# A change to a kernel

A Trainium2 kernel in Tile. Each change is traced through the code before it is run; then its result is given, and at the end why.

## The inputs

The reference program's inputs, by name, type and shape:

~~~text
x: float32 [32, 128, 128]
cond_1024: float32 [32, 128]
L0_cond_weight: float32 [128, 128]
L0_attn_W_qkv: float32 [128, 3072]
L0_attn_W_out: float32 [1024, 128]
L0_cond2_W_f: float32 [128, 128]
L0_cond2_b_f: float32 [128]
L0_cond2_W_i: float32 [128, 128]
L0_cond2_b_i: float32 [128]
L0_cond2_W_h: float32 [128, 128]
L0_cond2_b_h: float32 [128]
L0_ffn_cn_w1: float32 [128, 128]
L0_ffn_cn_b1: float32 [128]
L0_ffn_cn_w2: float32 [128, 64]
L0_ffn_cn_b2: float32 [64]
L0_ffn_cn_w3: float32 [64, 32]
L0_ffn_cn_b3: float32 [32]
L0_ffn_cn_w4: float32 [32, 1]
L0_ffn_cn_b4: float32 [1]
L0_ffn_gc_w1: float32 [128, 64]
L0_ffn_gc_b1: float32 [64]
L0_ffn_gc_w2: float32 [64, 32]
L0_ffn_gc_b2: float32 [32]
L0_ffn_gc_w3: float32 [32, 1]
L0_ffn_gc_b3: float32 [1]
L0_ffn_adaptive_range: float32 [1]
L1_cond_gate_w: float32 [384, 4]
L1_cond_gate_b: float32 [4]
L1_cond_time_w: float32 [128, 8]
L1_cond_time_b: float32 [8]
L1_cond_ew1: float32 [4, 128, 512]
L1_cond_eb1: float32 [4, 512]
L1_cond_ew2: float32 [4, 512, 128]
L1_cond_eb2: float32 [4, 128]
L1_cond_sw1: float32 [128, 512]
L1_cond_sb1: float32 [512]
L1_cond_sw2: float32 [512, 128]
L1_cond_sb2: float32 [128]
L1_attn_Wq: float32 [128, 128]
L1_attn_bq: float32 [128]
L1_attn_Wk: float32 [128, 128]
L1_attn_bk: float32 [128]
L1_attn_Wv: float32 [128, 128]
L1_attn_bv: float32 [128]
L1_attn_gamma: float32 [128]
L1_attn_beta: float32 [128]
L1_cond2_base_layer: float32 [128, 128]
L1_cond2_w1: float32 [128, 128]
L1_cond2_b1: float32 [128]
L1_cond2_w2: float32 [128, 2048]
L1_cond2_b2: float32 [2048]
L1_cond2_ln_g: float32 [128]
L1_cond2_ln_b: float32 [128]
L1_ffn_slot_init: float32 [64, 128]
L1_ffn_w1: float32 [256, 64]
L1_ffn_b1: float32 [64]
L1_ffn_w2: float32 [64, 64]
L1_ffn_b2: float32 [64]
L1_ffn_tau: float32 [1]
L1_ffn_Wih: float32 [384, 128]
L1_ffn_Whh: float32 [384, 128]
L1_ffn_bih: float32 [384]
L1_ffn_bhh: float32 [384]
L1_ffn_wq: float32 [128, 32]
L1_ffn_bq: float32 [32]
L1_ffn_wk: float32 [128, 32]
L1_ffn_bk: float32 [32]
L1_ffn_wv: float32 [128, 128]
L1_ffn_bv: float32 [128]
L1_ffn_ln_g: float32 [128]
L1_ffn_ln_b: float32 [128]
L1_ffn_wvp: float32 [128, 128]
L1_ffn_bvp: float32 [128]
L1_ffn_wo: float32 [128, 128]
L1_ffn_bo: float32 [128]
~~~

## The kernel

This version passes the check below. Parts that the changes do not touch are left out, as marked.

~~~python
import math
from contextlib import ExitStack
import numpy as np
import concourse.bacc as bacc
import concourse.bass as bass
import concourse.tile as tile
from concourse import mybir
from concourse.bass_utils import run_bass_kernel_spmd
F32 = mybir.dt.float32
BF16 = mybir.dt.bfloat16
U32 = mybir.dt.uint32
I32 = mybir.dt.int32
AF = mybir.ActivationFunctionType
ALU = mybir.AluOpType
AX = mybir.AxisListType
P = 128
B = 32
S = 128
D = 128
NT = B * S
CB = 4
CH = CB * S
NCH = NT // CH
NEG = -1e30
IMM = -3.0e38
LH = S // 3
def _rows(a):
    a = np.asarray(a)
    out = np.zeros((P, a.shape[1]), np.float32)
    out[: a.shape[0]] = a
    return out
def _col(v):
    v = np.asarray(v)
    return v.reshape(v.shape[0], 1)
def _rep(v, n=P):
    v = np.asarray(v).reshape(1, -1)
    return np.broadcast_to(v, (n, v.shape[1]))
def _const_causal():
    q, k = np.arange(P)[:, None], np.arange(P)[None, :]
    return np.where(k <= q, 0.0, NEG).astype(np.float32)
def _const_twist():
    t = np.zeros((P, P), np.float32)
    for j in range(P):
        t[(j + 64) % P, j] = 1.0 if j < 32 or j >= 96 else -1.0
    return t
def _const_headmask():
    p, j = np.arange(P)[:, None] % 32 // 8, np.arange(4)[None, :]
    return np.where(p == j, 1.0 / math.sqrt(8.0), 0.0).astype(np.float32)
def _const_rankmask():
    p, j = np.arange(P)[:, None] // 8 % 4, np.arange(4)[None, :]
    return (p == j).astype(np.float32)
def _const_reset():
    r = np.ones((P, CH), np.float32)
    r[:, ::S] = 0.0
    return r
def _const_before():
    e, j = np.arange(4)[:, None], np.arange(4)[None, :]
    return np.broadcast_to((j < e).astype(np.float32).reshape(1, 16), (2 * CB, 16))
EW = 512 + 512 + 4 + 1 + S
# ... lines 60 to 72 left out
def _packs(i):
# ... lines 74 to 78 left out
    base = [
        ("ident", np.eye(P, dtype=np.float32)),
        ("causal", _const_causal()),
        ("cond_w", g("L0_cond_weight")),
        ("condT", cond.T),
# ... lines 84 to 92 left out
        ("cn_b2", _col(np.tile(n0("cn_b2"), 2))),
        ("cn_b3", _col(np.tile(n0("cn_b3"), 2))),
# ... lines 95 to 109 left out
        ("f_b1", _col(np.tile(f("b1"), 2))),
# ... lines 111 to 127 left out
    mix = [
# ... lines 129 to 134 left out
        ("cn_w3", np.tile(n0("cn_w3"), (2, 1))),
        ("cn_w4", np.tile(np.broadcast_to(n0("cn_w4"), (32, P)), (2, 1))),
# ... lines 137 to 163 left out
    ffn = [
        ("f_w1a", f("w1")[:D]),
        ("f_w1b", np.tile(f("w1")[D:], (1, 2))),
        ("f_w2", np.tile(f("w2"), (2, 1))),
        ("f_slotT", f("slot_init").T),
        ("f_wih", f("Wih").T),
        ("f_whh", f("Whh").T),
        ("f_wq", f("wq")),
        ("f_wk", f("wk")),
        ("f_wv", f("wv")),
        ("f_wvpT", f("wvp").T),
        ("f_wo", f("wo")),
        ("f_b2", _rep(f("b2"))),
        ("f_bv", _rep(f("bv"))),
        ("f_bo", _rep(f("bo"))),
    ]
    expert = [("expert", _expert_rows(c))]
    return {"expert": expert, "base": base, "attn0": attn0, "attn0o": attn0o, "mix": mix, "moe": moe, "attn1": attn1, "ffn": ffn, "lowr": lowr}
class Staggered:
    def __init__(self, *lags):
        self.lags, self.items, self.t = lags, [], 0
    def push(self, *stages):
        self.items.append(stages)
        self._step()
    def older(self, *stages):
        self.items.append(stages)
        self._stages(range(1, len(self.lags)))
    def newest(self):
        self._stages(range(1))
        self.t += 1
    def _stages(self, ks):
        for k in ks:
            n = self.t - self.lags[k]
            if 0 <= n < len(self.items) and k < len(self.items[n]) and self.items[n][k]:
                self.items[n][k]()
    def _step(self):
        self._stages(range(len(self.lags)))
        self.t += 1
    def flush(self):
        for _ in range(max(self.lags)):
            self._step()
def program(ctx, tc, out, xT, packs, where):
    nc = tc.nc
    pinned = []
    class Pinned:
        def __init__(self, engine, pinned):
            self.engine, self.pinned = engine, pinned
        def __getattr__(self, name):
            f = getattr(self.engine, name)
            def call(*args, **kwargs):
                ins = f(*args, **kwargs)
                return tc.keep_in_program_order(ins) if self.pinned else ins
            return call
    pinned_g = []
    V, T, G, A = Pinned(nc.vector, pinned), Pinned(nc.tensor, pinned), Pinned(nc.gpsimd, pinned_g), nc.scalar
    wpool = ctx.enter_context(tc.tile_pool(name="weights", bufs=1))
    psum = ctx.enter_context(tc.tile_pool(name="psum", bufs=1, space=bass.MemoryType.PSUM))
    small = ctx.enter_context(tc.tile_pool(name="small", bufs=1))
    loaded = {}
    def load(name, pool, eng):
        ap = packs[name]
        t = pool.tile([P, ap.shape[1]], F32, tag="w_" + name, name="w_" + name, bufs=1)
        n = ap.shape[1]
        step = 2048
        for c0 in range(0, n, step):
            c1 = min(n, c0 + step)
            eng.dma_start(t[:, c0:c1], ap[:, c0:c1])
        loaded[name] = t
    def w(name):
        pack, rows, c0, n = where[name]
        return loaded[pack][:rows, c0 : c0 + n]
    RING = "AABBBCCC"
    turn = {"all": 0, "scores": 0}
    short = []
    def bank(tag):
        return psum.tile([P, 512], F32, tag="ps" + tag, name="ps", bufs=RING.count(tag))
    def ps():
        if short:
            return bank("C")
        turn["all"] += 1
        return bank(RING[(turn["all"] - 1) % 8])
    def ps_scores():
        turn["scores"] += 1
        return bank(RING[(turn["scores"] - 1) % 5])
    def mm(out_, lhsT, rhs, start=True, stop=True):
        T.matmul(out_, lhsT=lhsT, rhs=rhs, start=start, stop=stop)
    def inner(ap, n):
        return ap.unsqueeze(2).to_broadcast([ap.shape[0], ap.shape[1], n])
    def outer(ap, n):
        return ap.unsqueeze(1).to_broadcast([ap.shape[0], n, ap.shape[1]])
    def tt(eng, out_, a, b, op):
        eng.tensor_tensor(out_, a, b, op)
    X = wpool.tile([P, NT], F32, tag="X", name="X")
    load("base", wpool, nc.sync)
    for g in range(NCH):
        (nc.sync if g % 2 else nc.scalar).dma_start(X[:, bass.ts(g, CH)], xT[:, bass.ts(g, CH)])
    def col(g):
        return X[:, bass.ts(g, CH)]
    def b3(ap):
        return ap.rearrange("p (b s) -> p b s", s=S)
    def halves(ap):
        return ap.rearrange("p (u t) -> p u t", u=2)
    ident = w("ident")
    ones = w("ones")
    causal = w("causal")
    condT = w("condT")
    def stile(shape, name):
        return small.tile(shape, F32, tag=name, name=name)
    def rstd_of(var, shape, name, eps):
        t = stile(shape, name)
        V.tensor_scalar(t, var, eps, None, ALU.add)
        A.activation(t, t, AF.Sqrt)
        V.reciprocal(t, t)
        return t
# ... lines 278 to 295 left out
    T.transpose(p_ae[:, :B], ae, ident[:B, :B])
    V.tensor_scalar(aeT, p_ae[:, :B], w("a_ln_g"), w("a_ln_b"), ALU.mult, ALU.add)
    def act(*args, **kwargs):
        return tc.keep_in_program_order(A.activation(*args, **kwargs))
    silu_c = stile([P, B], "silu_c")
    mpool = ctx.enter_context(tc.tile_pool(name="mixs", bufs=2))
    left, right = ExitStack(), ExitStack()
    apool = left.enter_context(tc.tile_pool(name="a0", bufs=2))
    tpool = ctx.enter_context(tc.tile_pool(name="t2", bufs=2, side="right"))
    qpool = right.enter_context(tc.tile_pool(name="a0q", bufs=2, side="right"))
    load("attn0", qpool, nc.gpsimd)
    load("attn0o", apool, nc.gpsimd)
    load("mix", wpool, nc.sync)
    load("moe", wpool, nc.sync)
    load("attn1", wpool, nc.sync)
    load("ffn", wpool, nc.sync)
    load("lowr", qpool, nc.sync)
    w_qkv, w_out = w("w_qkv"), w("w_out")
    twice16 = wpool.tile([P, 2, P], BF16, tag="twice16", name="twice16")
    for u in range(2):
        V.tensor_copy(halves(twice16[:, u, :]), outer(ident[:, bass.ts(u, 64)], 2))
    bars16 = wpool.tile([P, P], BF16, tag="bars16", name="bars16")
    V.tensor_scalar(bars16, ident, NEG, None, ALU.mult)
    causal16 = qpool.tile([P, 3, 64], BF16, tag="causal16", name="causal16", bufs=1)
    V.memset(causal16[:, 0], 0.0)
    V.tensor_copy(causal16[:, 1:3], outer(causal[:, 0:64], 2))
    zeros = wpool.tile([P, S], F32, tag="zeros", name="zeros")
    G.memset(zeros, 0.0)
    def const(name, src, scale):
        t = stile([P, 1], name)
        V.tensor_scalar(t, src, scale, None, ALU.mult)
        return t
    hb3 = const("hb3", w("gc_b3"), 0.5)
    hb4 = const("hb4", w("cn_b4"), 0.5)
    ar7 = const("ar7", w("arange"), 0.7)
    ar3 = const("ar3", w("arange"), 0.3)
    hTs, qks, vs, oTs = {}, {}, {}, {}
    def modulated(g):
        bs = slice(g * CB, (g + 1) * CB)
        xs = qpool.tile([P, CH], F32, tag="xs", name="xs", bufs=1)
        tt(G, b3(xs), b3(col(g)), inner(ysT[:, bs], S), ALU.mult)
        p = ps()
        mm(p, w("cond_w"), xs)
        hTs[g] = qpool.tile([P, CH], F32, tag="hT", name="hT")
        tt(V, b3(hTs[g]), b3(p), inner(dT[:, bs], S), ALU.mult)
    def projections(h):
        g, u = h // 2, h % 2
        qks[h], vs[h] = {}, {}
        def qk(i):
            c0 = (4 * u + i // 2) * P + (i % 2) * 1024
            p = ps()
            mm(p, w_qkv[:, c0 : c0 + P], hTs[g])
            t = qpool.tile([P, CH], F32, tag="qk", name="qk", bufs=16)
            act(t, p, AF.Copy, scale=1.0 if i % 2 else 0.125)
            qks[h][i] = t
        def vv(b):
            c0 = 2048 + u * 512
            p = ps()
            mm(p, hTs[g][:, bass.ts(b, S)], w_qkv[:, c0 : c0 + 512])
            t = apool.tile([P, 8, 64], F32, tag="v", name="v", bufs=8)
            act(t, p.rearrange("p (h d) -> p h d", d=64), AF.Copy)
            o = apool.tile([P, 4, 64], F32, tag="vo", name="vo", bufs=8)
            nc.sync.dma_start(o[64:P], t[0:64, 4:8])
            vs[h][b] = t, o
        return [lambda i=i: qk(i) for i in range(8)] + [lambda b=b: vv(b) for b in range(4)]
    def unit(h, b):
        g = h // 2
        cs = bass.ts(b, S)
        q2 = slice(b * S, b * S + 64), slice(b * S + 64, b * S + S)
        at = {}
        if b == 0:
            oTs[h] = apool.tile([P, 4, CH], F32, tag="oT", name="oT")
        def scores():
            two = [ps()[:, 0 : 3 * S].rearrange("p (c k) -> p c k", k=192) for par in range(2)]
            for par in range(2):
                mm(two[par], twice16[:, 0, :], outer(causal16.rearrange("p u k -> p (u k)"), 2), stop=False)
            for late in (1, 0):
                for slot in range(2):
                    for k in range(4):
                        par, side = k % 2, (k // 2 + k) % 2
                        r = slice(64 * par, 64 * par + 64)
                        i = 2 * slot + side
                        o = two[par][64 * side : 64 * side + 64, slot, slice(0, S) if late else slice(S, 192)]
                        mm(o, qks[h][2 * i][r, q2[late]], qks[h][2 * i + 1][r, cs if late else q2[0]], start=False, stop=not late and slot == 1)
            s = apool.tile([P, 6, S], F32, tag="s_sb", name="s_sb", bufs=5)
            m6 = apool.tile([P, 2, 2, 3], F32, tag="s_max6", name="s_max6", bufs=5)
            nm = apool.tile([P, 2, 2], F32, tag="s_max", name="s_max", bufs=5)
            for par in range(2):
                V.tensor_reduce(m6[:, par], two[par].rearrange("p c (n k) -> p c n k", k=64), AX.X, ALU.max, negate=True)
                tt(V, nm[:, par], m6[:, par, :, 0], m6[:, par, :, 1], ALU.min)
                tt(V, s[:, 4:6, bass.ts(par, 64)], two[par][:, :, S:192], inner(m6[:, par, :, 2], 64), ALU.add)
                for slot in range(2):
                    act(s[:, 2 * par + slot], two[par][:, slot, 0:S], AF.Exp, bias=nm[:, par, slot : slot + 1])
            act(s[:, 4:6], s[:, 4:6], AF.Exp)
            sm = apool.tile([P, 8], F32, tag="s_sum", name="s_sum", bufs=5)
            late, early = s[:, 0:4], s[:, 4:6].rearrange("p c (n k) -> p (c n) k", k=64)
            if h == 2 * NCH - 1 and b >= CB - 2:
                V.tensor_reduce(sm[:, 0:4], late, AX.X, ALU.add)
                V.tensor_reduce(sm[:, 4:8], early, AX.X, ALU.add)
                V.reciprocal(sm, sm)
                tt(V, late, late, inner(sm[:, 0:4], S), ALU.mult)
                tt(G, early, early, inner(sm[:, 4:8], 64), ALU.mult)
            else:
                half = apool.tile([P, 4, 64], F32, tag="s_half", name="s_half")
                tt(G, half, late[:, :, 0:64], late[:, :, 64:128], ALU.add)
                part = apool.tile([P, 8, 32], F32, tag="s_part", name="s_part")
                tt(G, part[:, 0:4], half[:, :, 0:32], half[:, :, 32:64], ALU.add)
                tt(G, part[:, 4:8], early[:, :, 0:32], early[:, :, 32:64], ALU.add)
                V.tensor_reduce(sm, part, AX.X, ALU.add)
                V.reciprocal(sm, sm)
                tt(G, late, late, inner(sm[:, 0:4], S), ALU.mult)
                tt(G, early, early, inner(sm[:, 4:8], 64), ALU.mult)
            at["s"] = s
        def turned():
            pT = apool.tile([P, 6, S], F32, tag="pT", name="pT", bufs=3)
            p = ps()
            for i in range(4):
                T.transpose(p[:, bass.ts(i, S)], at["s"][:, i, :], ident)
            act(pT[:, 0:4], b3(p), AF.Copy)
            p = ps()
            for i in range(2):
                T.transpose(p[:, bass.ts(i, S)], at["s"][:, 4 + i, :], ident)
            V.tensor_copy(pT[:, 4:6], b3(p)[:, 0:2])
            at["pT"] = pT
        def values():
            p = ps()
            (v, vo), pT = vs[h][b], at["pT"]
            for late in (1, 0):
                for i in range(4):
                    slot, side = i // 2, i % 2
                    for par in range(2):
                        o = p[64 * par : 64 * par + 64, i * S + 64 * late : i * S + 64 * late + 64]
                        r = slice(0, P) if late else slice(64 * par, 64 * par + 64)
                        vh = v[r, 4 * par + i, :] if late or not par else vo[r, i, :]
                        mm(o, vh, pT[r, 2 * par + slot if late else 4 + slot, bass.ts(side, 64)])
            V.tensor_copy(oTs[h][:, :, cs], b3(p))
        def projected():
            u = h % 2
            p = ps()
            for m in range(4):
                mm(p, w_out[:, bass.ts(4 * u + m, D)], oTs[h][:, m, :], start=(m == 0), stop=(m == 3))
            tt(V, col(g), col(g), p, ALU.add)
        return [scores, turned, values] + ([projected] if b == CB - 1 else [])
    Fs = {}
    def recurrence(g, three):
        bs = slice(g * CB, (g + 1) * CB)
        F = mpool.tile([P, CH], F32, tag="F", name="F", bufs=3)
        I, C, R = three
# ... lines 444 to 463 left out
        for b in range(CB):
            cs = bass.ts(b, S)
            V.tensor_tensor_scan(C[:, cs], F[:, cs], zeros, condT[:, g * CB + b : g * CB + b + 1], ALU.mult, ALU.add)
            V.tensor_tensor_scan(
                b3(R)[:, b, ::-1], b3(F)[:, b, ::-1], zeros, 1.0, ALU.mult, ALU.add
            )
        tt(G, I, I, R, ALU.mult)
# ... lines 471 to 474 left out
    def twisted(g0, cyc, turned):
# ... lines 476 to 478 left out
        at = {}
        def first():
            at["h1"] = []
            for g in gs:
                p = ps()
                mm(p, w("cn_w1"), Fs[g])
                h1 = mpool.tile([P, CH], F32, tag="h1", name="h1")
                act(h1, p, AF.Gelu, bias=w("cn_b1"))
                at["h1"].append(h1)
            if cyc == 0:
                gct = mpool.tile([P, nb], F32, tag="gct", name="gct")
                for k, g in enumerate(gs):
                    V.tensor_reduce(gct[:, k * CB : (k + 1) * CB], b3(Fs[g]), AX.X, ALU.add)
                V.tensor_scalar(gct, gct, 1.0 / S, None, ALU.mult)
                p = ps()
                mm(p[:64, :nb], w("gc_w1"), gct)
                at["g1"] = mpool.tile([64, nb], F32, tag="g1", name="g1")
                act(at["g1"], p[:64, :nb], AF.Gelu, bias=w("gc_b1"))
        def second():
            p = ps()
            for k in range(2):
                mm(p[64 * k : 64 * k + 64], w("cn_w2"), at["h1"][k])
            at["h2"] = mpool.tile([P, CH], F32, tag="h2", name="h2", bufs=1)
            act(at["h2"], p, AF.Gelu, bias=w("cn_b2"))
            if cyc == 0:
                p = ps()
                mm(p[:32, :nb], w("gc_w2"), at["g1"])
                at["g2"] = mpool.tile([32, nb], F32, tag="g2", name="g2")
                act(at["g2"], p[:32, :nb], AF.Gelu, bias=w("gc_b2"))
        def third():
# ... lines 509 to 512 left out
            at["h3"] = mpool.tile([64, CH], F32, tag="h3", name="h3", bufs=1)
            act(at["h3"], p[:64], AF.Gelu, bias=w("cn_b3"))
            if cyc == 0:
                p = ps()
                mm(p[:, :nb], w("gc_w3"), at["g2"])
                tg = mpool.tile([P, nb], F32, tag="tg", name="tg")
                act(tg, p[:, :nb], AF.Tanh, bias=hb3, scale=0.5)
                cBs[g0] = mpool.tile([P, nb], F32, tag="cB", name="cB")
                V.tensor_scalar(cBs[g0], tg, ar7, 0.1, ALU.mult, ALU.add)
        def fourth():
            two = [ps(), ps()]
            for k in range(2):
                r = slice(32 * k, 32 * k + 32)
                mm(two[k], w("cn_w4")[r], at["h3"][r])
            at["th"] = []
            for k, g in enumerate(gs):
                th = mpool.tile([P, CH], F32, tag="th", name="th")
                act(th, two[k], AF.Tanh, bias=hb4, scale=0.5)
                at["th"].append(th)
            at["TF"] = turned
            if cyc == 0:
# ... lines 534 to 536 left out
        def coupled():
            for k, g in enumerate(gs):
                th = at["th"][k]
                cB = cBs[g0][:, k * CB : (k + 1) * CB]
                V.scalar_tensor_tensor(b3(th), b3(th), ar3, inner(cB, S), ALU.mult, ALU.add)
                F, TF = Fs[g], at["TF"][k]
                if cyc < 2:
                    v = mpool.tile([P, CH], F32, tag="h1", name="v")
                    tt(G, v, th, F, ALU.mult)
                tt(V, th, th, TF, ALU.mult)
                tt(G if k else V, F, F, th, ALU.add)
                if cyc < 2:
                    tt(V if cyc == 0 else G, turned[k], TF, v, ALU.subtract)
                if cyc == 2:
                    tt(G, col(g), col(g), Fs[g], ALU.add)
# ... lines 552 to 554 left out
    def routed(g0):
        nb = 2 * CB
        bs = slice(g0 * CB, g0 * CB + nb)
        def rt(shape, name, dt=F32):
            return mpool.tile(shape, dt, tag="r_" + name, name="r_" + name, bufs=1)
# ... lines 560 to 590 left out
        eq = rt([nb, 4, 4], "eq")
        tt(V, gt, outer(gl, 4), inner(gl, 4), ALU.is_gt)
        tt(V, eq, outer(gl, 4), inner(gl, 4), ALU.is_equal)
        tt(V, eq, eq, w("before").rearrange("p (e j) -> p e j", j=4), ALU.mult)
        tt(V, gt, gt, eq, ALU.add)
# ... lines 596 to 606 left out
        hotx = rt([nb, 2, 4], "hotx")
        tt(V, hotx, hot, outer(w("experts"), 2), ALU.mult)
        V.tensor_reduce(pick[:, 0:2], hotx, AX.X, ALU.add)
        tt(V, hotx, hot, outer(gl, 2), ALU.mult)
        V.tensor_reduce(pick[:, 2:4], hotx, AX.X, ALU.add)
        wd = rt([nb, 4, nb], "wd")
        tt(V, wd, inner(pick, nb), outer(ident[:nb, :nb], 4), ALU.mult)
        yield
        yield
        p = ps()
        mm(p[:, : 4 * nb], ones[:nb, :], wd.rearrange("p e b -> p (e b)"))
        rows = small.tile([P, 2, nb], U32, tag=f"rows{g0}", name="rows")
# ... lines 619 to 622 left out
    def prepared():
        p = ps()
        mm(p[:, :B], w("a_w1"), aeT)
        ah = stile([P, B], "ah")
        act(ah, p[:, :B], AF.Gelu, bias=w("a_b1"))
        p = ps()
        for k in range(16):
            mm(p[:, bass.ts(k, B)], w("a_w2")[:, bass.ts(k, P)], ah)
        xab = mpool.tile([P, CH], F32, tag="h1", name="xab").rearrange("p (k b r) -> p k b r", k=2, r=8)
        for k in range(2):
            tt(
                V,
                xab[:, k].rearrange("p b r -> p r b"),
                p[:, bass.ts(k, 256)].rearrange("p (r b) -> p r b", b=B),
                inner(w("a_b2")[:, 8 * k : 8 * k + 8], B),
                ALU.add,
            )
        p = ps()
        for i in range(2):
            for k in range(2):
                T.transpose(
                    p[:, bass.ts(2 * i + k, P)], xab[:, i, 16 * k : 16 * k + 16, :].rearrange("p b r -> p (b r)"), ident
                )
        V.tensor_copy(xabT, p.rearrange("p (i k d) -> p i k d", k=2, d=P))
        smean = stile([P, 1], "smean")
        V.tensor_reduce(smean, w("f_slotT"), AX.X, ALU.add)
        V.tensor_scalar(smean, smean, 1.0 / NS, None, ALU.mult)
        p = ps()
        mm(p[:, 0:1], w("f_w1b"), smean)
        tt(V, cb1, p[:, 0:1], w("f_b1"), ALU.add)
        V.tensor_scalar(itau, w("f_tau"), -1.0, None, ALU.mult)
        tt(V, itau, itau, w("f_tau"), ALU.max)
        V.tensor_scalar(itau, itau, 0.1, None, ALU.add)
        V.reciprocal(itau, itau)
        V.tensor_scalar(b2t, w("f_b2"), itau, None, ALU.mult)
        tt(V, bg, w("f_bih"), w("f_bhh"), ALU.add)
        p = ps()
        for k in range(3):
            mm(p[:, bass.ts(k, NS)], w("f_whh")[:, bass.ts(k, P)], w("f_slotT"))
        for k in range(2):
            V.tensor_scalar(gh[:, k], p[:, bass.ts(k, NS)], bg[:, k : k + 1], None, ALU.add)
        V.tensor_scalar(ghn, p[:, 2 * NS : 3 * NS], w("f_bhh")[:, 2:3], 0.5, ALU.add, ALU.mult)
        p = ps()
        mm(p[:, :P], w("f_wvpT"), w("f_wo"))
        V.tensor_copy(wvo, p[:, :P])
        bx = stile([P, P], "cw2")
        V.tensor_scalar(bx, ones, w("f_bvp"), None, ALU.mult)
        p = ps()
        mm(p[:, :P], bx, w("f_wo"))
        tt(V, bvo, p[:, :P], w("f_bo"), ALU.add)
    NS = 64
# ... lines 674 to 678 left out
    gh = stile([P, 2, NS], "gh")
    ghn = stile([P, NS], "ghn")
    wvo = stile([P, P], "wvo")
    bvo = stile([P, P], "bvo")
    cBs = {}
    NH = 2 * NCH
    modulated(0)
    for piece in projections(0):
        piece()
    pipe = Staggered(0, 3, 4, 5)
    turned = {}
    running = []
    for h in range(NH):
        pieces = projections(h + 1) if h + 1 < NH else []
        for b in range(CB):
            k = h - 6
            cycle = b == 2 and 0 <= k < NH - 7 and k % 4 < 3
            work = []
            if cycle:
                if k % 4 == 0:
                    turned = [tpool.tile([P, CH], F32, tag="t2", name="tw") for _ in range(2)]
                work = twisted(2 * (k // 4), k % 4, turned)
                work[0]()
            (pipe.older if cycle else pipe.push)(*unit(h, b))
            for gen in list(running):
                if next(gen, gen) is gen:
                    running.remove(gen)
            if b == 1 and h >= 3 and h % 2 == 1:
                gen = recurrence((h - 3) // 2, [apool.tile([P, CH], F32, tag="rec%d" % i, name="rec", bufs=1) for i in range(3)])
                next(gen)
                running.append(gen)
            if b == 0 and h % 2 == 0 and h + 2 < NH:
                modulated(h // 2 + 1)
            if h == NH - 1 and b == 2:
                pinned_g.append(True)
            if cycle and h == NH - 2:
                prepared()
            if b == 3 and k >= 0 and k % 4 == 2:
                running.append(routed(2 * (k // 4)))
            for i in range(3):
                if pieces:
                    pieces[3 * b + i]()
                if work:
                    work[i + 1]()
            if work:
                pinned.append(True)
                pipe.newest()
                work[4]()
                pinned.pop()
    right.close()
    xpool = ctx.enter_context(tc.tile_pool(name="l1x", bufs=1, side="right", reuse_waits="tile"))
    pool = None
    hmask = w("hmask")
    V1 = []
    def rest_opened():
        nonlocal pool
        left.close()
        pool = ctx.enter_context(tc.tile_pool(name="l1", bufs=1, reuse_waits="tile"))
        for i in range(2):
            v = pool.tile([P, 2 * CB, 8, 32], F32, tag=f"v{i}", name="v1")
            G.memset(v[:, :, :, 8:32], 0.0)
            G.memset(v[:, :, :, 8:9], 1.0)
            V1.append((v, pool.tile([P, CB, 8, 32], F32, tag=f"vo{i}", name="v1o")))
    XMs, Rs, MVs, prep = {}, {}, {}, {}
    known = set()
    short.append(True)
    def experts(g):
        xm = XMs[g] = xpool.tile([P, CH], F32, tag="xm", name="xm", bufs=3)
        rows, wB = picks[g - g % 2]
        at = {}
        def fetch(i):
            b, r = i // 2, i % 2
            k = g % 2 * CB + b
            ew = at["ew", i] = xpool.tile([P, EW], F32, tag="ew", name="ew", bufs=5)
            G.indirect_dma_start(ew, None, table, bass.IndirectOffsetOnAxis(ap=rows[:, r, k : k + 1], axis=0))
        def shared_in(k):
            p = bank("B")
            mm(p, w("sw1")[:, bass.ts(k, P)], col(g))
            hid = at["hid", k] = xpool.tile([P, CH], F32, tag="he", name="hid", bufs=5)
            act(hid, p, AF.Gelu_apprx_tanh, bias=w("sb1")[:, k : k + 1])
        def shared_out(k):
            hid = at["hid", k]
            if k == 0:
                at["p"] = bank("A")
            mm(at["p"], w("sw2")[:, bass.ts(k, D)], hid, start=(k == 0), stop=(k == 3))
            if k == 3:
                act(xm, at["p"], AF.Identity, bias=w("sb2"))
        def chosen_in(i):
            if ("ew", i) not in at:
                fetch(i)
            ew = at["ew", i]
            p = bank("B")
            for j in range(4):
                mm(p[:, bass.ts(j, S)], ew[:, bass.ts(j, P)], col(g)[:, bass.ts(i // 2, S)])
            he = at["he", i] = xpool.tile([P, 4, S], F32, tag="he", name="he", bufs=5)
            for j in range(4):
                act(he[:, j, :], p[:, bass.ts(j, S)], AF.Gelu_apprx_tanh, bias=ew[:, 1024 + j : 1025 + j])
        def chosen_out(i):
            b, r = i // 2, i % 2
            k = g % 2 * CB + b
            cs = bass.ts(b, S)
            if i % 4 == 0:
                at["y"] = bank("A")
# ... lines 782 to 785 left out
            t = xpool.tile([P, S], F32, tag="ye", name="ye", bufs=3)
            V.scalar_tensor_tensor(t, y, ew[:, 1028:1029], ew[:, 1029:EW], ALU.add, ALU.mult)
            V.scalar_tensor_tensor(xm[:, cs], t, wB[:, r, k : k + 1], xm[:, cs], ALU.mult, ALU.add)
        ins = [lambda k=k: shared_in(k) for k in range(4)] + [lambda i=i: chosen_in(i) for i in range(8)]
        outs = [lambda k=k: shared_out(k) for k in range(4)] + [lambda i=i: chosen_out(i) for i in range(8)]
        return ins, outs, [lambda i=i: fetch(i) for i in range(8)]
    def attention_inputs(g):
        xm = XMs[g]
        vf = mpool.tile([P, CB, D], F32, tag="h3", name="vf", bufs=1)
        qm = pool.tile([P, CB], F32, tag="qm", name="qm", bufs=2)
        for k in range(2):
            p = ps()
            p3 = p[:, : 2 * (D + 1)].rearrange("p (b d) -> p b d", d=D + 1)
            for e in range(2):
                mm(p3[:, e], xm[:, bass.ts(2 * k + e, S)], w("wv"))
            tt(V, vf[:, 2 * k : 2 * k + 2], p3[:, :, 0:D], outer(w("bv"), 2), ALU.add)
            V.tensor_scalar(qm[:, 2 * k : 2 * k + 2], p3[:, :, D], 0.0, None, ALU.not_equal)
        mask16 = pool.tile([P, CB, S], BF16, tag="mask16", name="mask16", bufs=2)
# ... lines 804 to 806 left out
        qT = pool.tile([P, CH], F32, tag="qT", name="qT", bufs=2)
        pk = ps()
        mm(pk, w("wk"), xm)
        kT = pool.tile([P, CH], F32, tag="kT", name="kT", bufs=2)
# ... lines 811 to 813 left out
        MVs[g] = pool.tile([P, CB, 2], F32, tag="mv", name="mv", bufs=2)
# ... lines 815 to 817 left out
        for b in range(CB):
            mm(p[:, bass.ts(b, S)], mask16[:, b, :], bars16)
        tt(V, mask16, b3(p), outer(causal, CB), ALU.add)
        yield
        p = ps()
        for b in range(CB):
            T.transpose(p[:, bass.ts(b, S)], xm[:, bass.ts(b, S)], ident)
        R = Rs[g] = pool.tile([P, CB, D], F32, tag="R", name="R", bufs=2)
        act(R, b3(p), AF.Copy)
        yield
        v, vo = V1[g % 2]
# ... lines 829 to 831 left out
    def attention(g, b):
        cs = bass.ts(b, S)
        q2 = slice(b * S, b * S + 64), slice(b * S + 64, b * S + S)
        qT, kT, mask16, qm = prep[g]
        at = {}
        def masks(hg):
            if hg == 0:
                at["km"] = pool.tile([P, 4, S], F32, tag="km", name="km")
                tt(G, at["km"], outer(kT[:, cs], 4), inner(hmask, S), ALU.mult)
                at["p"] = []
            p = ps_scores()
            mm(p[:, 0 : 2 * S], twice16[:, 1, :], outer(mask16[:, b], 2), stop=False)
            mm(p[:, 2 * S : 3 * S], twice16[:, 0, :], outer(mask16[:, b, 0:64], 2), start=False, stop=False)
            at["p"].append(p)
        def scores():
            for late in (1, 0):
                for hg in range(4):
                    r = slice(32 * hg, 32 * hg + 32)
                    for side in range(2):
                        p = at["p"][hg][64 * side : 64 * side + 64, 0 : 2 * S] if late else at["p"][hg][64 * side : 64 * side + 64, 2 * S : 3 * S]
                        keys = at["km"][r, 2 * side : 2 * side + 2, : S if late else 64]
                        mm(p, qT[r, q2[late]], keys, start=False, stop=not late)
        def highest(hg):
            if hg == 0:
                at["m6"] = pool.tile([P, 4, 6], F32, tag="s1m6", name="s1m6", bufs=2)
                at["nm"] = pool.tile([P, 4, 2], F32, tag="s1max", name="s1max", bufs=2)
            p = at["p"][hg][:, 0 : 3 * S].rearrange("p (c k) -> p c k", k=64)
            V.tensor_reduce(at["m6"][:, hg, :], p, AX.X, ALU.max, negate=True)
            if hg % 2:
                c = slice(hg - 1, hg + 1)
                tt(V, at["nm"][:, c], at["m6"][:, c, 0:4:2], at["m6"][:, c, 1:4:2], ALU.min)
        def weights(hg):
            if hg == 0:
                at["s"] = pool.tile([P, 12, S], F32, tag="s1", name="s1", bufs=2)
            for u in range(2):
                act(at["s"][:, 2 * hg + u, :], at["p"][hg][:, bass.ts(u, S)], AF.Exp, bias=at["nm"][:, hg, u : u + 1])
        def early(hg):
            p = at["p"][hg][:, 2 * S : 3 * S]
            tt(V, halves(at["s"][:, 8 + hg, :]), halves(p), inner(at["m6"][:, hg, 4:6], 64), ALU.add)
        def early_weights():
            if "e" not in at:
                act(at["s"][:, 8:12], at["s"][:, 8:12], AF.Exp)
            at["e"] = True
        def turned(c):
            p = at["t", c] = ps()
            for j in range(4):
                T.transpose(p[:, bass.ts(j, S)], at["s"][:, 4 * c + j, :], ident)
        def kept(c):
            if "pT" not in at:
                at["pT"] = pool.tile([P, 12, S], F32, tag="p1T", name="p1T", bufs=2)
            p = at["t", c]
            act(at["pT"][:, bass.ts(c, 4)], b3(p), AF.Copy)
        def values():
            p = at["v"] = ps()
            (v, vo), pT = V1[g % 2], at["pT"]
            for late in (1, 0):
                for hg in range(4):
                    for j in range(4):
                        side, u = j // 2, j % 2
                        o = p[32 * j : 32 * j + 32, hg * S + 64 * late : hg * S + 64 * late + 64]
                        r = slice(0, P) if late else slice(64 * u, 64 * u + 64)
                        k = 2 * hg + u if late else 8 + hg
                        vh = v[r, 2 * b + u, 2 * hg + side, :] if late or not u else vo[r, b, 2 * hg + side, :]
                        mm(o, vh, pT[r, k, 64 * side : 64 * side + 64])
        def valued():
            oS = mpool.tile([P, 4, S], F32, tag="th", name="oS")
            act(oS, b3(at["v"]), AF.Copy)
            at["o"] = oS
        def back():
            p = at["n"] = ps()
            for hg in range(4):
                T.transpose(p[:, bass.ts(hg, P)], at["o"][:, hg, :], ident)
        def sums():
            r = at["r"] = pool.tile([P, 16], F32, tag="rsum1", name="rsum1", bufs=2)
            V.reciprocal(r, at["n"].rearrange("p (h d) -> p h d", d=32)[:, :, 8])
        def normed():
            po = at["n"].rearrange("p (h d) -> p h d", d=32)
            o = pool.tile([P, 16, 8], F32, tag="o1", name="o1", bufs=2)
            V.scalar_tensor_tensor(o, po[:, :, 0:8], qm[:, b : b + 1], inner(at["r"], 8), ALU.mult, ALU.mult)
            Rb = Rs[g][:, b, :]
            tt(G, Rb, Rb, o.rearrange("p h d -> p (h d)"), ALU.add)
# ... lines 913 to 917 left out
    def moments(g, b):
        if (g, b) not in known:
            st = pool.tile([P, 6], F32, tag="st", name="st", bufs=2)
            V.bn_stats(st, Rs[g][:, b, :])
            V.bn_aggr(MVs[g][:, b, :], st)
        known.add((g, b))
    def root_of(var, name, eps):
        shape = [P, var.shape[1]]
        v, y, t = (pool.tile(shape, F32, tag=name + k, name=name, bufs=2) for k in "vyt")
        V.tensor_scalar(v, var, eps, None, ALU.add)
        V.tensor_scalar(t.bitcast(I32), v.bitcast(I32), 1, None, ALU.arith_shift_right)
        V.tensor_scalar(y.bitcast(I32), t.bitcast(I32), -1.0, float(0x5F3759DF), ALU.mult, ALU.add)
        for _ in range(3):
            tt(V, t, y, y, ALU.mult)
            V.scalar_tensor_tensor(t, t, -0.5, v, ALU.mult, ALU.mult)
            V.scalar_tensor_tensor(y, t, 1.5, y, ALU.add, ALU.mult)
        return y
    XCs, XNs, HSs, ALs, SIs, RZs, SNs, TKs, Ys, ATs = ({} for _ in range(10))
    W4 = CB * NS
    def s4(ap):
        return ap.rearrange("p (b s) -> p b s", s=NS)
    LWs = {}
    def layer_made(r):
        k, e = r // 2, slice(64 * (r % 2), 64 * (r % 2) + 64)
        rb = mpool.tile([P, CB, S], F32, tag="h3", name="rb", bufs=1)
        tt(G, rb[e], outer(xabT[e, 1, k, :], CB), inner(w("umask")[e], S), ALU.mult)
        yield
        two = [ps(), ps()]
        for i in range(2):
            e = slice(64 * (r % 2) + 32 * i, 64 * (r % 2) + 32 * i + 32)
            mm(two[i], xabT[e, 0, k, :], rb[e].rearrange("p b s -> p (b s)"))
        for i in range(2):
            lw = LWs[2 * r + i] = mpool.tile([P, CB, D], F32, tag="h1", name="lw")
            tt(V, lw, b3(two[i]), outer(w("a_base"), CB), ALU.add)
    def after_attention(g, alone=False):
        R, mv = Rs[g], MVs[g]
# ... lines 954 to 956 left out
        nm = pool.tile([P, CB], F32, tag="nmr", name="nmr", bufs=2)
# ... lines 958 to 970 left out
        xc = XCs[g] = mpool.tile([P, CH], F32, tag="F", name="xc", bufs=3)
# ... lines 972 to 980 left out
        xn = XNs[g] = pool.tile([P, CB, D + 1], F32, tag="xn", name="xn", bufs=2)
        G.memset(xn[:, :, D : D + 1], 1.0)
        p = ps()
        for b in range(CB):
            T.transpose(p[:, bass.ts(b, S)], xc[:, bass.ts(b, S)], ident)
        act(xn[:, :, 0:D], b3(p), AF.Copy)
    def hidden_alone(g):
        p = HSs[g, 0]
        HSs[g, 0] = mpool.tile([P, CH], F32, tag="h2", name="hs", bufs=1)
        act(HSs[g, 0][:NS], p[:NS], AF.Gelu, bias=cb1[:NS])
    def hidden(r):
        p = HSs[r]
        HSs[r] = mpool.tile([P, CH], F32, tag="h2", name="hs", bufs=1)
        act(HSs[r], p, AF.Gelu, bias=cb1)
    def routes_top(g):
        alone = (g, 0) in HSs
        e = slice(0, NS) if alone else slice(g % 2 * NS, g % 2 * NS + NS)
        hs = HSs[g, 0] if alone else HSs[g // 2]
        p = ps()
        for b in range(CB):
            mm(p[:, bass.ts(b, NS)], hs[e, bass.ts(b, S)], w("f_w2")[e])
        two = tpool.tile([P, CH], F32, tag="t2", name="lg").rearrange("p (k b s) -> p k b s", k=2, s=NS)
        lg, mr = two[:, 0], two[:, 1]
        p3 = p[:, : CB * NS].rearrange("p (b s) -> p b s", s=NS)
        V.scalar_tensor_tensor(lg, p3, itau, outer(b2t, CB), ALU.mult, ALU.add)
        m8 = pool.tile([P, CB, 8], F32, tag="m8", name="m8", bufs=2)
        ALs[g] = lg, mr
# ... lines 1008 to 1012 left out
    def routes_exp(*gs):
        for g in gs:
            lg, mr = ALs[g]
            act(lg, lg, AF.Exp)
    def routes(g):
        lg, mr = ALs[g]
        tt(V, lg, lg, mr, ALU.mult)
        sm = pool.tile([P, CB], F32, tag="smr", name="smr")
        V.tensor_reduce(sm, lg, AX.X, ALU.add)
        V.reciprocal(sm, sm)
        al = pool.tile([P, CB, NS], F32, tag="al", name="al", bufs=2)
# ... lines 1024 to 1032 left out
        rd = pool.tile([P, 2], F32, tag="rd", name="rd")
        V.tensor_scalar(rd, p3[:, :, D], 1e-8, None, ALU.add)
        V.reciprocal(rd, rd)
        si = pool.tile([P, 2, D], F32, tag="si", name="si")
# ... lines 1037 to 1040 left out
        alT = ATs[g] = pool.tile([P, 2, S], F32, tag="alT", name="alT", bufs=2)
        act(alT, p[:, : 2 * S].rearrange("p (q s) -> p q s", s=S), AF.Copy)
        yield
        p = ps()
        for q in range(2):
            T.transpose(p[:, bass.ts(q, P)], si[:, q, :], ident)
        siT = SIs[g] = pool.tile([P, W4], F32, tag="siT", name="siT", bufs=2)
        act(siT, p[:, :W4], AF.Copy)
    def slots_new(g):
        siT = SIs[g]
        p = ps()
        for k in range(2):
            ks = bass.ts(k, P)
            mm(p[:, bass.ts(k, W4)], w("f_wih")[:, ks], siT)
        rz = pool.tile([P, 2, W4], F32, tag="rz", name="rz", bufs=2)
        r, z = rz[:, 0, :], rz[:, 1, :]
        for k in range(2):
            tt(V, s4(rz[:, k]), s4(p[:, bass.ts(k, W4)]), outer(gh[:, k], CB), ALU.add)
        yield
        act(rz, rz, AF.Tanh, scale=0.5)
        p = ps()
        mm(p[:, :W4], w("f_wih")[:, 2 * P : 3 * P], siT)
        yield
        V.scalar_tensor_tensor(s4(r), s4(r), 1.0, outer(ghn, CB), ALU.add, ALU.mult)
        n = pool.tile([P, W4], F32, tag="n", name="n", bufs=2)
        V.scalar_tensor_tensor(n, p[:, :W4], w("f_bih")[:, 2:3], r, ALU.add, ALU.add)
        yield
        act(n, n, AF.Tanh)
        tt(V, s4(r), outer(w("f_slotT"), CB), s4(n), ALU.subtract)
        V.scalar_tensor_tensor(r, z, 1.0, r, ALU.add, ALU.mult)
        sn = SNs[g] = pool.tile([P, W4], F32, tag="sn", name="sn", bufs=2)
# ... lines 1072 to 1075 left out
        for k, (wt, bt) in enumerate((("f_wq", "f_bq"), ("f_wk", "f_bk"))):
            mm(p[:32, bass.ts(k, W4)], w(wt), sn)
            t = pool.tile([32, W4], F32, tag=wt, name="slot_qk")
            act(t, p[:32, bass.ts(k, W4)], AF.Identity, bias=w(bt))
            qk.append(t)
        p = ps()
        for b in range(CB):
            mm(p[:64, bass.ts(b, D)], sn[:, bass.ts(b, NS)], w("f_wv"))
        sv = pool.tile([64, CB, D], F32, tag="svs", name="svs", bufs=2)
        tt(V, sv, p[:64].rearrange("p (b d) -> p b d", d=D), outer(w("f_bv")[:64], CB), ALU.add)
        yield
        p = ps()
# ... lines 1088 to 1093 left out
        m = pool.tile([P, 2], F32, tag="sl_max", name="sl_max", bufs=2)
        V.tensor_reduce(m, p3, AX.X, ALU.max)
        s = pool.tile([P, 2, NS], F32, tag="sl_s", name="sl_s", bufs=2)
        tt(V, s, p3, inner(m, NS), ALU.subtract)
        TKs[g] = s, m, sv
    def slots_exp(*gs):
        for g in gs:
            act(TKs[g][0], TKs[g][0], AF.Exp, scale=float(32 ** -0.5))
    def slots_told(g):
        s, m, sv = TKs[g]
        sn = SNs[g]
        pinned.append(True)
        V.tensor_reduce(m, s, AX.X, ALU.add)
        V.reciprocal(m, m)
        tt(V, s, s, inner(m, NS), ALU.mult)
        pinned.pop()
        yield
        p = ps()
# ... lines 1112 to 1115 left out
        pT = pool.tile([64, 2, P], F32, tag="sl_pT", name="sl_pT")
        act(pT, p[:64, : 2 * P].rearrange("p (q s) -> p q s", s=P), AF.Copy)
        y = Ys[g] = pool.tile([P, 2, D], F32, tag="y", name="y", bufs=2)
        act(y, p[:, 2 * D :].rearrange("p (q d) -> p q d", d=D), AF.Copy)
        yield
        ot = mpool.tile([P, CB, D], F32, tag="h1", name="ot")
        p4 = ps()
        for b in range(CB):
            T.transpose(p4[:, bass.ts(b, S)], col(g)[:, bass.ts(b, S)], ident)
        act(ot, b3(p4), AF.Copy)
        p = ps()
        for q in range(2):
            qs = bass.ts(q, D)
            for e in range(2):
                es = slice(64 * e, 64 * e + 64)
                mm(p[es, qs], pT[:, q, es], sv[:, 2 * q + e, :])
        tt(V, y, y, p[:, : 2 * D].rearrange("p (q d) -> p q d", d=D), ALU.add)
        yield
        mv = pool.tile([P, 2, 2], F32, tag="ymv", name="ymv", bufs=2)
        for q in range(2):
            st = pool.tile([P, 6], F32, tag="st", name="st", bufs=2)
# ... lines 1137 to 1146 left out
        yT = pool.tile([P, 2 * P], F32, tag="yT", name="yT")
# ... lines 1148 to 1152 left out
        sv = pool.tile([P, 2, D], F32, tag="sv", name="sv")
        tt(V, sv, p[:, : 2 * D].rearrange("p (q d) -> p q d", d=D), outer(bvo, 2), ALU.add)
        yield
        two = [ps(), ps()]
        for q in range(2):
            for e in range(2):
                es = slice(64 * e, 64 * e + 64)
                mm(two[e][:, bass.ts(q, D)], ATs[g][es, q, :], sv[es, q, :])
        for e in range(2):
            o3 = ot.rearrange("p (q e) d -> p q e d", e=2)[:, :, e, :]
            t3 = two[e][:, : 2 * D].rearrange("p (q d) -> p q d", d=D)
            tt(V, o3, o3, t3, ALU.add)
        nc.sync.dma_start(out[g * CB : (g + 1) * CB].rearrange("b s d -> s b d"), ot)
    def beta_added(g):
        G.tensor_scalar(col(g), col(g), w("beta"), None, ALU.add)
    TURN, NP = 24 + 2 * CB, NCH // 2
    END = TURN * NP
    plan = {}
    def at(i, f, *args):
        plan.setdefault(i, []).append((f, args))
    at(24, routed, NCH - 4)
    at(26, routed, NCH - 2)
    def first_pieces():
# ... lines 1176 to 1178 left out
        def tick():
            for gen in list(running):
                if next(gen, gen) is gen:
                    running.remove(gen)
        def several(*fs):
            for f in fs:
                f()
        def cycle(g0, cyc, turned, k, n):
            several(*ins[k : k + n])
            for i, f in enumerate(twisted(g0, cyc, turned)):
                several(f, *outs[k + i : min(k + i + 1, k + n)])
        several(pipe.push, ins[0], tick, pipe.push, ins[1], fetches[0], tick, outs[0], fetches[1])
        several(pipe.push, ins[2], outs[1], tick, fetches[2], pipe.push, ins[3], outs[2], fetches[3], pipe.push, outs[3])
        pinned_g.clear()
        tick()
        cycle(NCH - 4, 1, turned, 4, 4)
        cycle(NCH - 4, 2, turned, 8, 3)
        gen = recurrence(NCH - 1, [apool.tile([P, CH], F32, tag="rec%d" % i, name="rec", bufs=1) for i in range(3)])
        next(gen)
        running.append(gen)
        several(ins[11], ins[12], tick, outs[11], ins[13], tick, outs[12], ins[14], tick, outs[13], outs[14], tick)
        rest_opened()
        for _ in attention_inputs(0):
            pass
        last = [tpool.tile([P, CH], F32, tag="t2", name="tw") for _ in range(2)]
        for cyc in range(3):
            cycle(NCH - 2, cyc, last, 15 + 3 * cyc, 3)
    for r in range(NP):
        a, c = 2 * r, 2 * r + 1
# ... lines 1208 to 1214 left out
        if r == NP - 1:
            for g, n in ((a, t - 2), (c, t + 2)):
                at(n, after_attention, g, True)
                at(n + 5, hidden_alone, g)
                at(n + 6, routes_top, g)
# ... lines 1220 to 1225 left out
        at(t + 0, after_attention, a)
        if not r:
            at(t + 0, layer_made, r)
        at(t + 3, after_attention, c)
# ... lines 1230 to 1237 left out
        at(t + 25, slots_exp, a, c)
        t += TURN + 5 if r < NP - 2 else TURN - 1
        at(t, slots_told, a)
        at(t + (2 if r < NP - 2 else 4), slots_told, c)
    line = []
    def advance(item=None, between=()):
        line.append(item)
        w1, t1, v1, b1 = (line[-k] if k <= len(line) else None for k in (2, 3, 4, 5))
        def do(it, name, *args):
            if it:
                it[name](*args)
        first, last = between or ((), ())
        pinned.append(True)
        do(t1, "turned", 0)
        do(w1, "highest", 0)
# ... lines 1253 to 1281 left out
        do(v1, "normed")
        if not item:
            do(w1, "early_weights")
        for f in last:
            f()
        pinned.pop()
    def steps(i):
        for gen in list(running):
            if next(gen, gen) is gen:
                running.remove(gen)
        for f, args in plan.get(i, []):
            gen = f(*args)
            if gen is not None and next(gen, gen) is not gen:
                running.append(gen)
    for i in range(END + 2 * TURN):
        r, k = i // TURN, i % TURN
        if i < 24:
# ... lines 1299 to 1302 left out
            continue
        if r < NP and k == 0:
            ins, outs, _ = (p + q for p, q in zip(experts(2 * r), experts(2 * r + 1)))
            ins[0]()
        if k < 3 and 1 <= r <= NP:
            advance()
        if k >= 24 and r < NP:
            b = k - 23
            if k == 24:
                inputs = attention_inputs(2 * r + 1)
            between = [], [lambda: steps(i)]
            if k < 26:
                between[0].append(lambda: next(inputs))
            if k < 27:
                between[1].append(lambda: next(inputs, None))
            advance(attention(2 * r + b // CB, b % CB) if b < 2 * CB else None, between)
            continue
        if r < NP:
# ... lines 1321 to 1328 left out
def build(inputs):
    nc = bacc.Bacc("TRN2", target_bir_lowering=False, num_devices=1)
    x = np.asarray(inputs["x"])
    arrays = {"in_xT": np.ascontiguousarray(x.transpose(2, 0, 1).reshape(D, NT))}
    where = {}
    for pack, parts in _packs(inputs).items():
        c0 = 0
        cols = []
        for name, a in parts:
            where[name] = (pack, a.shape[0], c0, a.shape[1])
            c0 += a.shape[1]
            cols.append(_rows(a))
        arrays["in_" + pack] = np.concatenate(cols, axis=1)
    args = {
        n: nc.dram_tensor(n, a.shape, mybir.dt.from_np(a.dtype), kind="ExternalInput").ap() for n, a in arrays.items()
    }
    out = nc.dram_tensor("out_x", (B, S, D), F32, kind="ExternalOutput").ap()
    with tile.TileContext(nc) as tc, ExitStack() as ctx:
        packs = {n[3:]: ap for n, ap in args.items() if n != "in_xT"}
        program(ctx, tc, out, args["in_xT"], packs, where)
    return nc, arrays
def kernel(**inputs):
    nc, arrays = build(inputs)
    r = run_bass_kernel_spmd(nc, [arrays], core_ids=[0])
    return r.results[0]["out_x"]
~~~

## The check

Each version is built for the chip and then run in the instruction-level simulator with its race detector on. The run must end, and the outputs must be finite and agree with the reference within bounds. A version can fail by a data race, a semaphore race, a deadlock, NaN or inf, wrong values, a read of memory that it has not written, or a refusal by the build. The simulator fills memory that was never written with NaN and refuses most reads of bytes that still belong to an earlier tile. Tile gives a tile its slot at its first write; tiles of one tag take their slots in the order in which the code first writes them, while other ready work may be reordered; a deadlock over slots is found when the kernel is built.

## Change 1, to the kernel above

~~~diff
--- before.py
+++ after.py
@@ -185,9 +185,10 @@
     def push(self, *stages):
         self.items.append(stages)
         self._step()
-    def older(self, *stages):
+    def comes(self, *stages):
         self.items.append(stages)
-        self._stages(range(1, len(self.lags)))
+    def stages(self, *ks):
+        self._stages(ks)
     def newest(self):
         self._stages(range(1))
         self.t += 1
@@ -316,9 +317,8 @@
         V.tensor_copy(halves(twice16[:, u, :]), outer(ident[:, bass.ts(u, 64)], 2))
     bars16 = wpool.tile([P, P], BF16, tag="bars16", name="bars16")
     V.tensor_scalar(bars16, ident, NEG, None, ALU.mult)
-    causal16 = qpool.tile([P, 3, 64], BF16, tag="causal16", name="causal16", bufs=1)
-    V.memset(causal16[:, 0], 0.0)
-    V.tensor_copy(causal16[:, 1:3], outer(causal[:, 0:64], 2))
+    causal16 = qpool.tile([P, 2, 64], BF16, tag="causal16", name="causal16", bufs=1)
+    V.tensor_copy(causal16, outer(causal[:, 0:64], 2))
     zeros = wpool.tile([P, S], F32, tag="zeros", name="zeros")
     G.memset(zeros, 0.0)
     def const(name, src, scale):
@@ -330,6 +330,7 @@
     ar7 = const("ar7", w("arange"), 0.7)
     ar3 = const("ar3", w("arange"), 0.3)
     hTs, qks, vs, oTs = {}, {}, {}, {}
+    on_vector = []
     def modulated(g):
         bs = slice(g * CB, (g + 1) * CB)
         xs = qpool.tile([P, CH], F32, tag="xs", name="xs", bufs=1)
@@ -367,8 +368,6 @@
             oTs[h] = apool.tile([P, 4, CH], F32, tag="oT", name="oT")
         def scores():
             two = [ps()[:, 0 : 3 * S].rearrange("p (c k) -> p c k", k=192) for par in range(2)]
-            for par in range(2):
-                mm(two[par], twice16[:, 0, :], outer(causal16.rearrange("p u k -> p (u k)"), 2), stop=False)
             for late in (1, 0):
                 for slot in range(2):
                     for k in range(4):
@@ -376,7 +375,9 @@
                         r = slice(64 * par, 64 * par + 64)
                         i = 2 * slot + side
                         o = two[par][64 * side : 64 * side + 64, slot, slice(0, S) if late else slice(S, 192)]
-                        mm(o, qks[h][2 * i][r, q2[late]], qks[h][2 * i + 1][r, cs if late else q2[0]], start=False, stop=not late and slot == 1)
+                        mm(o, qks[h][2 * i][r, q2[late]], qks[h][2 * i + 1][r, cs if late else q2[0]], start=bool(late) and slot == 0, stop=False)
+            for par in range(2):
+                mm(two[par][:, :, 64:192], twice16[:, 0, :], outer(causal16.rearrange("p u k -> p (u k)"), 2), start=False)
             s = apool.tile([P, 6, S], F32, tag="s_sb", name="s_sb", bufs=5)
             m6 = apool.tile([P, 2, 2, 3], F32, tag="s_max6", name="s_max6", bufs=5)
             nm = apool.tile([P, 2, 2], F32, tag="s_max", name="s_max", bufs=5)
@@ -411,7 +412,10 @@
             p = ps()
             for i in range(4):
                 T.transpose(p[:, bass.ts(i, S)], at["s"][:, i, :], ident)
-            act(pT[:, 0:4], b3(p), AF.Copy)
+            if on_vector:
+                V.tensor_copy(pT[:, 0:4], b3(p))
+            else:
+                act(pT[:, 0:4], b3(p), AF.Copy)
             p = ps()
             for i in range(2):
                 T.transpose(p[:, bass.ts(i, S)], at["s"][:, 4 + i, :], ident)
@@ -699,7 +703,12 @@
                     turned = [tpool.tile([P, CH], F32, tag="t2", name="tw") for _ in range(2)]
                 work = twisted(2 * (k // 4), k % 4, turned)
                 work[0]()
-            (pipe.older if cycle else pipe.push)(*unit(h, b))
+                pipe.comes(*unit(h, b))
+                on_vector.append(True)
+                pipe.stages(1)
+                on_vector.pop()
+            else:
+                pipe.push(*unit(h, b))
             for gen in list(running):
                 if next(gen, gen) is gen:
                     running.remove(gen)
@@ -711,20 +720,22 @@
                 modulated(h // 2 + 1)
             if h == NH - 1 and b == 2:
                 pinned_g.append(True)
-            if cycle and h == NH - 2:
-                prepared()
             if b == 3 and k >= 0 and k % 4 == 2:
                 running.append(routed(2 * (k // 4)))
             for i in range(3):
                 if pieces:
                     pieces[3 * b + i]()
                 if work:
+                    if i == 0:
+                        pipe.stages(2, 3)
                     work[i + 1]()
             if work:
                 pinned.append(True)
                 pipe.newest()
                 work[4]()
                 pinned.pop()
+                if h == NH - 2:
+                    prepared()
     right.close()
     xpool = ctx.enter_context(tc.tile_pool(name="l1x", bufs=1, side="right", reuse_waits="tile"))
     pool = None
~~~

### Trace

1. The hunks, in order.
   - `Staggered`: `older` becomes `comes` (append only) and `stages(*ks)`. `newest` is unchanged.
   - `causal16` goes from [P,3,64] to [P,2,64] in `qpool` and its memset goes.
   - `on_vector = []` is a new list.
   - `scores`: the two mask matmuls that opened each bank go. The score matmuls take `start=bool(late) and slot == 0, stop=False`. A mask matmul on `two[par][:, :, 64:192]` follows with `start=False`.
   - `turned`: the copy of `pT[:, 0:4]` goes to VectorE when `on_vector` is set.
   - Main loop: in a cycle, stage 1 runs first, stages 2 and 3 run after `pieces[3*b]`, and `prepared()` moves behind `work[4]`.

2. Mask value. `twice16[:, 0, :]` holds ident[k, j] in both halves, so the product at output row m is rhs row m % 64.
   - Before, the rhs per slot was 64 zeros, causal, causal, over columns 0:192.
   - Now the rhs is `outer(causal16.rearrange("p u k -> p (u k)"), 2)`, which is [128,2,128], and the output is [128,2,128] at columns 64:192.
   - Columns 64:128 are the late queries against keys 64 to 127, and 128:192 are the early queries against keys 0 to 63. The shapes agree, and the dropped columns 0:64 only ever received zero.
   - All of `causal16` is written by `V.tensor_copy(causal16, outer(causal[:, 0:64], 2))`, so the missing memset leaves no unwritten byte.

3. Does each bank × quadrant get exactly one clearing matmul, before anything else there? With `side = (k // 2 + k) % 2`, slot 0 and late 1:
   - k=0: par 0, side 0.
   - k=1: par 1, side 1.
   - k=2: par 0, side 1.
   - k=3: par 1, side 0.

   Each writes 64 partitions, which is two quadrants. The Trainium skill's PSUM page states that `first_mm` clears the written bits over the whole 2 KiB bank on the quadrants written. Par 0 therefore clears quadrants 0,1 at k=0 and 2,3 at k=2. Par 1 clears 2,3 at k=1 and 0,1 at k=3. No second start falls on the same bank and quadrants.

4. Do the later matmuls overwrite or add as needed?
   - Slot 1 late writes bank columns 192:320 with `start=False`: bits clear, so it overwrites.
   - Late 0, slot 0 writes 128:192 and slot 1 writes 320:384: clear again, so both overwrite.
   - The mask writes 64:192 and 256:384. All of those columns now have their bits set, so it adds.

   Score plus -1e30 rounds as -1e30 plus score did. Columns 0:64 and 192:256 hold the bare scores. The printed `masks` already opens columns 2S:3S with `start=False` after a start on 0:2S, which is the same rule of the bits.

5. Can the scheduler put a slot 1 matmul ahead of the slot 0 start, now that no full-width matmul overlaps both? A start coming second would clear bits already set, and the mask would then replace scores.
   - Within one bank, slot 0 precedes slot 1 in the code.
   - Slot 0 needs `qks` 0 to 3 and slot 1 needs 4 to 7. `act` writes these through `keep_in_program_order` in order 0 to 7, so slot 0 inputs are never ready later.
   - The PSUM slot itself is obtained at the first write, and it serves every matmul of that bank alike.
   - If `two[1]` is free before `two[0]`, k=1 and k=3 go first and still precede par 1's slot 1.

   Earlier code order within one bank of one PSUM tile keeps the starts in front. On the engine itself the skill's TensorE page has matmuls start and complete in program order. This rests on the queue order that Tile gives two TensorE instructions in one bank of one tile, not on an overlapping write.

6. Row tiles. Par 0 scores use rows 0–63 and par 1 scores rows 64–127, each in its own bank. The mask uses all 128 rows, so it overlaps the row groups of the matmuls before it in either bank. The hazard that the PSUM page names is two distinct row tiles in one bank; a full-height matmul meeting a 64-row one was present before, in the other order. The two sides within a bank are column tiles of one row tile, which that page permits.

7. The readers are `V.tensor_reduce`, the early `tt` and `act` Exp. All come after the mask in the code and overlap its columns, or share its bank. The `act` over 0:S overlaps at 64:128. The stop flag is now on the mask only; earlier it sat only on the slot 1 early matmuls, so nothing depends on a stop for every column.

8. `Staggered`, run by hand at h=6, b=2: t = 26.
   - `comes` appends item 26; `stages(1)` runs `turned` of item 23; `stages(2, 3)` runs `values` of item 22.
   - Item 21 is h=5, b=1, with three stages only, so `k < len(self.items[n])` skips `projected`.
   - `newest` runs `scores` of 26 and sets t to 27.

   The middle trip h=10 has t=42 (items 39, 38) and the last, h=14, has t=58 (55, 54). Every stage still runs once.

9. Slots under the new order.
   - `pT` has 3 buffers; items t-4 and t-3 are live, two.
   - `v` has 8: `vv(0)` of h+1 at i=2 replaces that of (h-1, 0), whose `values` ran at (h, 0). `values` of (h-1, 2) runs at i=0 of this trip, before `vv(2)` at b=3.
   - `qk` piece 6 replaces (h-1)'s, last read at (h-1, 3).

   PSUM tiles are evacuated in the step that takes them, except for pairs, and the ring count per trip is unchanged. No cycle appears.

10. `on_vector`: `V.tensor_copy(pT[:, 0:4], b3(p))` is a PSUM read and an SBUF write of [128,4,128] on VectorE, which is legal. The list is made before any `unit` runs and popped straight after stage 1.

11. `prepared()`: NH = 16, so a cycle at h=14 means k=8, cyc 0, and `work` is non-empty; the call happens once. `xab` takes tag "h1" (2 buffers) after `first`'s two tiles and `coupled`'s two `v` tiles, whose last reads are earlier in the code. Its results are read only in the later layer. The left-out lines of `first`, `third`, `fourth` and `recurrence` cannot be checked for further uses.

12. Weighing. No printed line yields a fault. The riskiest new access is the mask's `start=False` add onto bits set by separate starts; it is closed by `start=bool(late) and slot == 0` together with the loop order that places slot 0 before slot 1. On the chip a reordering that breaks it would show as wrong values, but the code order kept within one bank of one tile gives it no opening. The forecast is a pass.

Verdict before the run: it passes the check (chance of passing: 86 in 100).

### Result

The version passed the check.

## Why change 1 passed

A near version deadlocked:

~~~text
DeadlockException: Deadlock detected!
Tile xab_5912 (needed by I-5913, InstTensorTensor from kernel.py::215) is waiting for a slot of tag 'h1' of pool 'mixs' (bufs=2); all of that tag's slots are held by h1_5866, h1_5870.
If the tiles on a line above must be live at the same time, raise bufs= for their tag or give some of them another tag.
  line 1362, in kernel: nc, arrays = build(inputs)
  line 1357, in build: with tile.TileContext(nc) as tc, ExitStack() as ctx:
~~~

From that version to this one:

~~~diff
--- before.py
+++ after.py
@@ -721,6 +721,4 @@
             if h == NH - 1 and b == 2:
                 pinned_g.append(True)
-            if cycle and h == NH - 2:
-                prepared()
             if b == 3 and k >= 0 and k % 4 == 2:
                 running.append(routed(2 * (k // 4)))
@@ -737,4 +735,6 @@
                 work[4]()
                 pinned.pop()
+                if h == NH - 2:
+                    prepared()
     right.close()
     xpool = ctx.enter_context(tc.tile_pool(name="l1x", bufs=1, side="right", reuse_waits="tile"))
~~~

The place that could most easily have broken is `xab`, which takes tag `h1` of pool `mixs` (bufs=2). `first` fills both slots at `work[0]()`, and their readers are the `second` matmuls on `at["h1"][k]`, at `work[1]`.

In the near version `prepared()` stood between the two. The message shows the result: `xab_5912` waits for a slot of `h1` while `h1_5866` and `h1_5870` hold both.

Here `prepared()` follows `work[4]()`. By then the `h1` readers, and those of `coupled`'s two `v` tiles on the same tag, all come earlier in the code, so `xab` waits on earlier work only.

The older passing kernel also called `prepared()` before `second`. Its `mm` and the `xab` add were unpinned there, so `second` could run ahead. In the near version something stopped that. Likely it was the bank order: the transposes of `xab` take a `ps()` bank first written only after `xab`, and same-tag banks are first written in code order. `second`'s bank comes 7 turns after that one, against 6 in the older kernel, since `values` now falls between. The tags themselves rest on left-out `ps()` calls.

The rule on first writes is the checker's; the slot holders come from the message.

The trace in hindsight. Step 11 has a false item: it lists left-out lines of `first`, but `first` is printed in full. Step 11 decided the case: it names tag "h1" with 2 buffers, the two tiles of `first` and the two `v` tiles, and puts their last reads before `xab`. Step 12 ranked the mask add as riskiest, whereas the near run shows that the position of `prepared()` was a real deadlock risk. Step 9 counts the ring per trip as unchanged, which recounts correctly, but does not look at the changed order of the turns. The pass is for this build in the simulator only; a chip was not run. Step 11 rightly noted that left-out lines of `third`, `fourth` and `recurrence` limit its check; the other gaps in `twisted` are at its head and after the printed part of `coupled`.

To carry over. When a block that borrows a full pool tag is moved, check that every reader of the tiles holding its slots precedes the borrower's first write in code. If a reader follows, check whether it can still run ahead, the order of its PSUM banks included.
